# A change to a kernel

A Trainium2 kernel in raw Bass. Each change is traced through the code before it is run; then its result is given, and at the end why.

## The inputs

From the reference program:

~~~python
kernel_name = 'mk_dlrm_tower_d1_rec_r8_3b22b2'
~~~

The reference program's inputs, by name, type and shape:

~~~text
dense_ctx: float32 [2048, 16]
ids: int32 [2048, 27]
tbl_0: float32 [1000, 128]
tbl_1: float32 [12500, 128]
tbl_2: float32 [1250, 128]
tbl_3: float32 [125000, 128]
tbl_4: float32 [12500, 128]
tbl_5: float32 [1000, 128]
tbl_6: float32 [1000, 128]
tbl_7: float32 [12500, 128]
tbl_8: float32 [1250, 128]
tbl_9: float32 [12500, 128]
tbl_10: float32 [1250, 128]
tbl_11: float32 [12500, 128]
tbl_12: float32 [12500, 128]
tbl_13: float32 [12500, 128]
tbl_14: float32 [1250, 128]
tbl_15: float32 [1000, 128]
tbl_16: float32 [12500, 128]
tbl_17: float32 [12500, 128]
tbl_18: float32 [1000, 128]
tbl_19: float32 [1000, 128]
tbl_20: float32 [1000, 128]
tbl_21: float32 [1000, 128]
tbl_22: float32 [1000, 128]
tbl_23: float32 [1000, 128]
tbl_24: float32 [1000, 128]
tbl_25: float32 [1000, 128]
tbl_26: float32 [1000, 128]
W_top1: float32 [3823, 512]
b_top1: float32 [512]
W_top2: float32 [512, 256]
b_top2: float32 [256]
W_top3: float32 [256, 1]
~~~

## The kernel

This version passes the check below.

~~~python
import concourse.bass as bass
from concourse import mybir
from contextlib import ExitStack
def dlrm_tower_kernel(nc, dense_ctx, ids, tables, w_top1, b_top1, w_top2, b_top2, w_top3, out):
    fp32 = mybir.dt.float32
    fp32r = mybir.dt.float32r
    i32 = mybir.dt.int32
    ALU = mybir.AluOpType
    ACT = mybir.ActivationFunctionType
    P = 128
    BATCH, NF = ids.shape
    D = tables[0].shape[1]
    NCTX = dense_ctx.shape[1]
    K1, H1 = w_top1.shape
    H2 = w_top2.shape[1]
    TILES = BATCH // P
    NPAIR = NF * (NF - 1) // 2
    NCOL = NPAIR + NCTX + 1
    assert D == P and K1 == NF * D + NCOL - 1 and H1 == 512 and BATCH % P == 0
    GF = 4
    GROUPS = [list(range(f, min(f + GF, NF))) for f in range(0, NF, GF)]
    NG = len(GROUPS)
    COL_CHUNKS = [(c, min(P, NCOL - c)) for c in range(0, NCOL, P)]
    NCC = len(COL_CHUNKS)
    FULL = NCOL // P
    REST = NCOL - FULL * P
    W1_CHUNKS = NF + NCC
    K2 = H1 // P
    PER = H1 // H2
    W_CHUNKS = W1_CHUNKS + K2 // PER
    STAGES = 6
    Q = 32
    NJ = P // Q
    GE = NF + 1
    XW = 2 * GE
    QB = 2
    UNIT = 2 * QB
    UNITS = Q // UNIT
    ctx = ExitStack()
    with ctx:
        def sb(name, shape, dt=fp32):
            return ctx.enter_context(nc.sbuf_tensor(name, shape, dt))
        def ps(name, shape):
            return ctx.enter_context(nc.psum_tensor(name, shape, fp32))
        def sem(name):
            return ctx.enter_context(nc.semaphore(name))
        w_hi = sb("w_hi", [P, W_CHUNKS, H1], fp32r)
        w_lo = sb("w_lo", [P, W_CHUNKS, H1], fp32r)
        emb_x = sb("emb_x", [P, 2, P, Q], fp32r)
        emb = sb("emb", [P, NF * D])
        g_buf = sb("g_buf", [P, 2 * Q * XW])
        gram = sb("gram", [P, NF, NF])
        cols = sb("cols", [P, NCOL])
        ctx_rows = sb("ctx_rows", [P, TILES, NCTX])
        cols_hi = sb("cols_hi", [P, NCC * P], fp32r)
        cols_lo = sb("cols_lo", [P, NCC * P], fp32r)
        h1 = sb("h1", [P, H1])
        h1_hi = sb("h1_hi", [P, H1], fp32r)
        h1_lo = sb("h1_lo", [P, H1], fp32r)
        h2 = sb("h2", [P, H2])
        b2_rows = sb("b2_rows", [P, H2])
        w3_rows = sb("w3_rows", [P, H2])
        ident = sb("ident", [P, P])
        idx = sb("idx", [P, TILES, NF], i32)
        y = sb("y", [P, TILES])
        g_raw = g_buf[:, 0:Q * XW].rearrange("p (q n) -> p q n", n=XW)
        g_turned = g_buf[:, Q * XW:2 * Q * XW].rearrange("p (n f) -> p n f", f=Q)
        stage = g_buf[:, 0:STAGES * H1].rearrange("p (s n) -> p s n", s=STAGES)
        ps_t = ps("ps_t", [P, 2, GF * P])
        ps_acc = ps("ps_acc", [P, 2, H1])
        ps_gram = ps("ps_gram", [P, 2, 512])
        ps_late = ps("ps_late", [P, 512])
        ps_h2 = ps("ps_h2", [P, 512])
        s_ids = sem("s_ids")
        s_ctx = sem("s_ctx")
        s_const = sem("s_const")
        s_w_raw = [sem(f"s_w_raw{s}") for s in range(STAGES)]
        s_gather = [sem(f"s_gather{g}") for g in range(NG)]
        s_zero = sem("s_zero")
        s_ident = sem("s_ident")
        s_pads = sem("s_pads")
        s_ones = sem("s_ones")
        s_w_hi = sem("s_w_hi")
        s_w_lo = sem("s_w_lo")
        s_pe_t = sem("s_pe_t")
        s_emb_hi = sem("s_emb_hi")
        s_emb_lo = sem("s_emb_lo")
        s_emb_mm = sem("s_emb_mm")
        s_gram = sem("s_gram")
        s_act_raw = sem("s_act_raw")
        s_dve_raw = sem("s_dve_raw")
        s_turned = sem("s_turned")
        s_sum = sem("s_sum")
        s_cols = sem("s_cols")
        s_cols_t = sem("s_cols_t")
        s_cols_hi = sem("s_cols_hi")
        s_cols_lo = sem("s_cols_lo")
        s_acc = sem("s_acc")
        s_h1 = sem("s_h1")
        s_h1_t = sem("s_h1_t")
        s_h1_hi = sem("s_h1_hi")
        s_h1_lo = sem("s_h1_lo")
        s_l2 = sem("s_l2")
        s_h2 = sem("s_h2")
        s_y = sem("s_y")
        s_stored = sem("s_stored")
        def emb_part(part, f):
            return emb_x[:, part, :, f]
        def group_part(part, g):
            return emb_x[:, part, :, GROUPS[g][0]:GROUPS[g][-1] + 1]
        def turned_bank(n, g):
            return ps_t[:, n % 2, 0:GF * P].rearrange("p (b f) -> p b f", f=GF)[:, :, 0:len(GROUPS[g])]
        def gram_weights(q):
            return emb_x[:, 0, NJ * q:NJ * (q + 1), :].rearrange("p j f -> p (j f)")
        def gram_stream(q):
            return emb_x[:, :, NJ * q:NJ * (q + 1), 0:GE].rearrange("p x j f -> p j x f")
        def raw_blocks(j, k):
            rows = slice(j * Q, (j + 1) * Q)
            source = ps_gram[rows, :, 0:QB * NJ * XW].rearrange("p b (q n) -> p b q n", q=QB)
            target = g_raw[rows, k * UNIT:(k + 1) * UNIT, :].rearrange("p (b q) n -> p b q n", q=QB)
            return target, source[:, :, :, j * XW:(j + 1) * XW]
        block = ctx.enter_context(nc.Block())
        @block.sync
        def _(sp):
            def load_weights(c):
                s = c % STAGES
                if c >= STAGES:
                    sp.wait_ge(s_w_lo, c - STAGES + 1)
                if c < W1_CHUNKS:
                    rows = min(P, K1 - c * P)
                    sp.dma_start(stage[0:rows, s, :],
                                 w_top1[c * P:c * P + rows, :]).then_inc(s_w_raw[s], 16)
                    if rows < P:
                        sp.dma_start(stage[rows:rows + 1, s, :],
                                     b_top1.rearrange("(o n) -> o n", o=1)).then_inc(s_w_raw[s], 16)
                else:
                    k = (c - W1_CHUNKS) * PER
                    sp.dma_start(stage[:, s, :].rearrange("p (k n) -> p k n", k=PER),
                                 w_top2[k * P:(k + PER) * P, :].rearrange("(k p) n -> p k n", p=P)
                                 ).then_inc(s_w_raw[s], 16)
            sp.dma_start(idx[:, :, :].rearrange("p t f -> p (t f)"),
                         ids.rearrange("(p t) f -> p (t f)", t=TILES)).then_inc(s_ids, 16)
            for c in range(W_CHUNKS):
                load_weights(c)
            rows = dense_ctx.rearrange("(q j t) c -> j q (t c)", j=NJ, t=TILES)
            for j in range(NJ):
                sp.dma_start(ctx_rows[j * Q:(j + 1) * Q, :, :].rearrange("p t c -> p (t c)"),
                             rows[j, :, :]).then_inc(s_ctx, 16)
            sp.wait_ge(s_y, TILES)
            sp.dma_start(out.rearrange("(p t) o -> p (t o)", t=TILES),
                         y[:, :]).then_inc(s_stored, 16)
            sp.wait_ge(s_stored, 16)
        @block.gpsimd
        def _(pool):
            pool.memset(ident[:, :], 0.0).then_inc(s_zero, 1)
            pool.wait_ge(s_zero, 1)
            pool.affine_select(out=ident[:, :], in_=ident[:, :], compare_op=ALU.not_equal, fill=1.0,
                               base=0, pattern=[[-1, P]], channel_multiplier=1).then_inc(s_ident, 1)
            pool.wait_ge(s_ids, 16)
            for t in range(TILES):
                for g in range(NG):
                    if t > 0:
                        pool.wait_ge(s_pe_t, NG * (t - 1) + g + 1)
                    for f in GROUPS[g]:
                        pool.indirect_dma_start(
                            out=emb[:, f * D:(f + 1) * D], out_offset=None, in_=tables[f],
                            in_offset=bass.IndirectOffsetOnAxis(ap=idx[:, t, f:f + 1], axis=0)
                        ).then_inc(s_gather[g], 16)
        @block.tensor
        def _(pe):
            def turn_group(t, g):
                n = NG * t + g
                pe.wait_ge(s_gather[g], (t + 1) * 16 * len(GROUPS[g]))
                if n >= 2:
                    pe.wait_ge(s_emb_lo, n - 1)
                for i, f in enumerate(GROUPS[g]):
                    last = pe.transpose(turned_bank(n, g)[:, :, i], emb[:, f * D:(f + 1) * D],
                                        ident[:, :])
                last.then_inc(s_pe_t, 1)
            def split_product(acc, x_hi, x_lo, c, lo, hi, start, stop):
                rows = x_hi.shape[0]
                pe.matmul(acc, x_hi, w_hi[0:rows, c, lo:hi], start=start, stop=False)
                pe.matmul(acc, x_hi, w_lo[0:rows, c, lo:hi], start=False, stop=False)
                return pe.matmul(acc, x_lo, w_hi[0:rows, c, lo:hi], start=False, stop=stop)
            def multiply(t, f):
                g = f // GF
                if f == 0 and t >= 2:
                    pe.wait_ge(s_h1, t - 1)
                if f == GROUPS[g][0]:
                    pe.wait_ge(s_emb_lo, NG * t + g + 1)
                    if t == 0:
                        pe.wait_ge(s_w_lo, GROUPS[g][-1] + 1)
                last = split_product(ps_acc[:, t % 2, :], emb_part(0, f), emb_part(1, f), f, 0, H1,
                                     start=(f == 0), stop=False)
                if f == GROUPS[g][-1]:
                    last.then_inc(s_emb_mm, 1)
            def multiply_group(t, g):
                for f in GROUPS[g]:
                    multiply(t, f)
            def gram_unit(t, k):
                if k == 0:
                    pe.wait_ge(s_emb_lo, NG * t + NG)
                    if t == 0:
                        pe.wait_ge(s_pads, 1)
                if UNITS * t + k > 0:
                    pe.wait_ge(s_act_raw, UNITS * t + k)
                    pe.wait_ge(s_dve_raw, UNITS * t + k)
                for i in range(UNIT):
                    q = k * UNIT + i
                    last = pe.matmul(
                        ps_gram[:, i // QB, (i % QB) * NJ * XW:(i % QB + 1) * NJ * XW],
                        gram_weights(q), gram_stream(q), start=True, stop=True)
                last.then_inc(s_gram, 1)
            def turn_columns(t):
                pe.wait_ge(s_cols, t + 1)
                if t == 0:
                    pe.wait_ge(s_ones, 1)
                for n, (c, k) in enumerate(COL_CHUNKS):
                    turned = ps_late[0:k, n * P:(n + 1) * P].rearrange("p (q j) -> p j q", j=NJ)
                    last = pe.transpose(turned, cols[:, c:c + k], ident[:, :])
                last.then_inc(s_cols_t, 1)
            def multiply_columns(t):
                pe.wait_ge(s_cols_hi, t + 1)
                pe.wait_ge(s_cols_lo, t + 1)
                if t == 0:
                    pe.wait_ge(s_w_lo, W_CHUNKS)
                for n, (c, k) in enumerate(COL_CHUNKS):
                    last = split_product(ps_acc[:, t % 2, :], cols_hi[0:k, n * P:(n + 1) * P],
                                         cols_lo[0:k, n * P:(n + 1) * P], NF + n, 0, H1,
                                         start=False, stop=(n == NCC - 1))
                last.then_inc(s_acc, 1)
            def turn_h1(t):
                pe.wait_ge(s_h1, t + 1)
                for k in range(K2):
                    last = pe.transpose(ps_late[:, k * P:(k + 1) * P], h1[:, k * P:(k + 1) * P],
                                        ident[:, :])
                last.then_inc(s_h1_t, 1)
            def layer_2(t):
                pe.wait_ge(s_h1_hi, t + 1)
                pe.wait_ge(s_h1_lo, t + 1)
                if t > 0:
                    pe.wait_ge(s_h2, t)
                for k in range(K2):
                    last = split_product(ps_h2[:, 0:H2], h1_hi[:, k * P:(k + 1) * P],
                                         h1_lo[:, k * P:(k + 1) * P], W1_CHUNKS + k // PER,
                                         (k % PER) * H2, (k % PER + 1) * H2,
                                         start=(k == 0), stop=(k == K2 - 1))
                last.then_inc(s_l2, 1)
            BEFORE_UNIT = [2, 2, 1, 1, 1, 2, 1, 1]
            assert len(BEFORE_UNIT) == UNITS and sum(BEFORE_UNIT) == NF - 4 * GF
            pe.wait_ge(s_ident, 1)
            turn_group(0, 0)
            turn_group(0, 1)
            for t in range(TILES):
                multiply_group(t, 0)
                turn_group(t, 2)
                multiply_group(t, 1)
                turn_group(t, 3)
                multiply_group(t, 2)
                if t > 0:
                    turn_columns(t - 1)
                turn_group(t, 4)
                if t > 0:
                    multiply_columns(t - 1)
                multiply_group(t, 3)
                turn_group(t, 5)
                if t > 0:
                    turn_h1(t - 1)
                turn_group(t, 6)
                f = 4 * GF
                for k in range(UNITS):
                    for _ in range(BEFORE_UNIT[k]):
                        multiply(t, f)
                        f += 1
                    gram_unit(t, k)
                    if t + 1 < TILES and k in (4, 6):
                        turn_group(t + 1, (k - 4) // 2)
                if t > 0:
                    layer_2(t - 1)
            t = TILES - 1
            turn_columns(t)
            multiply_columns(t)
            turn_h1(t)
            layer_2(t)
        @block.scalar
        def _(act):
            def split_weights(c):
                rows = P if c != W1_CHUNKS - 1 else REST
                loads = c // STAGES + 1 + (c == W1_CHUNKS - 1)
                act.wait_ge(s_w_raw[c % STAGES], 16 * loads)
                act.activation(w_hi[0:rows, c, :], stage[0:rows, c % STAGES, :],
                               ACT.Copy).then_inc(s_w_hi, 1)
            def split_group(t, g):
                n = NG * t + g
                act.wait_ge(s_pe_t, n + 1)
                if t > 0:
                    act.wait_ge(s_emb_mm, n - NG + 1)
                    act.wait_ge(s_gram, UNITS * t)
                act.activation(group_part(0, g), turned_bank(n, g),
                               ACT.Copy).then_inc(s_emb_hi, 1)
            def split_columns(t):
                act.wait_ge(s_cols_t, t + 1)
                if t > 0:
                    act.wait_ge(s_acc, t)
                act.activation(cols_hi[:, 0:FULL * P], ps_late[:, 0:FULL * P], ACT.Copy)
                act.activation(cols_hi[0:REST, FULL * P:NCC * P], ps_late[0:REST, FULL * P:NCC * P],
                               ACT.Copy).then_inc(s_cols_hi, 1)
            def relu_h1(t):
                act.wait_ge(s_acc, t + 1)
                if t > 0:
                    act.wait_ge(s_h1_t, t)
                act.activation(h1[:, :], ps_acc[:, t % 2, :], ACT.Relu).then_inc(s_h1, 1)
            def split_h1(t):
                act.wait_ge(s_h1_t, t + 1)
                if t > 0:
                    act.wait_ge(s_l2, t)
                act.activation(h1_hi[:, :], ps_late[:, :], ACT.Copy).then_inc(s_h1_hi, 1)
            def take_blocks(t, k):
                act.wait_ge(s_gram, UNITS * t + k + 1)
                if k == 0:
                    if t == 0:
                        act.wait_ge(s_w_lo, W_CHUNKS)
                    else:
                        act.wait_ge(s_turned, t)
                for j in (0, 1):
                    target, source = raw_blocks(j, k)
                    last = act.activation(target, source, ACT.Copy)
                last.then_inc(s_act_raw, 1)
            act.dma_start(b2_rows[:, :], b_top2.partition_broadcast(P)).then_inc(s_const, 16)
            act.dma_start(w3_rows[:, :],
                          w_top3.rearrange("k o -> (k o)").partition_broadcast(P)
                          ).then_inc(s_const, 16)
            for t in range(TILES):
                for g in range(NG):
                    if t == 0:
                        for c in GROUPS[g]:
                            split_weights(c)
                    split_group(t, g)
                    if t > 0 and g == 3:
                        split_columns(t - 1)
                    if t > 0 and g == 4:
                        relu_h1(t - 1)
                    if t > 0 and g == 5:
                        split_h1(t - 1)
                if t == 0:
                    for c in range(NF, W_CHUNKS):
                        split_weights(c)
                for k in range(UNITS):
                    take_blocks(t, k)
            split_columns(TILES - 1)
            relu_h1(TILES - 1)
            split_h1(TILES - 1)
        @block.vector
        def _(dve):
            def split_weights(c):
                rows = P if c != W1_CHUNKS - 1 else REST
                dve.wait_ge(s_w_hi, c + 1)
                dve.tensor_tensor(w_lo[0:rows, c, :], stage[0:rows, c % STAGES, :],
                                  w_hi[0:rows, c, :].bitcast(fp32),
                                  ALU.subtract).then_inc(s_w_lo, 1)
            def split_group(t, g):
                n = NG * t + g
                dve.wait_ge(s_emb_hi, n + 1)
                dve.tensor_tensor(group_part(1, g), turned_bank(n, g),
                                  group_part(0, g).bitcast(fp32),
                                  ALU.subtract).then_inc(s_emb_lo, 1)
            def take_blocks(t, k):
                dve.wait_ge(s_gram, UNITS * t + k + 1)
                if t == 0 and k == 0:
                    dve.wait_ge(s_w_lo, W_CHUNKS)
                for j in (2, 3):
                    target, source = raw_blocks(j, k)
                    last = dve.tensor_copy(target, source)
                last.then_inc(s_dve_raw, 1)
            def turn_blocks(t):
                dve.wait_ge(s_act_raw, UNITS * (t + 1))
                dve.wait_ge(s_dve_raw, UNITS * (t + 1))
                dve.transpose(g_turned.rearrange("p n f -> p (n f)"),
                              g_raw.rearrange("p q n -> p n q")).then_inc(s_turned, 1)
            def add_parts(t):
                dve.wait_ge(s_turned, t + 1)
                dve.tensor_tensor(gram[:, :, :], g_turned[:, 0:NF, 0:NF],
                                  g_turned[:, GE:GE + NF, 0:NF], ALU.add).then_inc(s_sum, 1)
            def pack_pairs(t, f_from, f_to):
                if f_from == 0:
                    dve.wait_ge(s_sum, t + 1)
                    if t == 0:
                        dve.wait_ge(s_ctx, 16 * NJ)
                    else:
                        dve.wait_ge(s_cols_t, t)
                    dve.tensor_copy(cols[:, NPAIR:NPAIR + NCTX], ctx_rows[:, t, :])
                for f in range(f_from, f_to):
                    c = f * (NF - 1) - f * (f - 1) // 2
                    last = dve.tensor_tensor(cols[:, c:c + NF - 1 - f], gram[:, f + 1:NF, f],
                                             g_turned[:, GE + f, f + 1:NF], ALU.add)
                if f_to == NF - 1:
                    last.then_inc(s_cols, 1)
            def split_columns(t):
                dve.wait_ge(s_cols_hi, t + 1)
                dve.tensor_tensor(cols_lo[:, 0:FULL * P], ps_late[:, 0:FULL * P],
                                  cols_hi[:, 0:FULL * P].bitcast(fp32), ALU.subtract)
                rest = slice(FULL * P, NCC * P)
                dve.tensor_tensor(cols_lo[0:REST, rest], ps_late[0:REST, rest],
                                  cols_hi[0:REST, rest].bitcast(fp32),
                                  ALU.subtract).then_inc(s_cols_lo, 1)
            def split_h1(t):
                dve.wait_ge(s_h1_hi, t + 1)
                dve.tensor_tensor(h1_lo[:, :], ps_late[:, :], h1_hi[:, :].bitcast(fp32),
                                  ALU.subtract).then_inc(s_h1_lo, 1)
            def layer_3(t):
                if t == 0:
                    dve.wait_ge(s_const, 32)
                dve.wait_ge(s_l2, t + 1)
                dve.tensor_tensor(h2[:, :], ps_h2[:, 0:H2], b2_rows[:, :],
                                  ALU.add).then_inc(s_h2, 1)
                dve.wait_ge(s_h2, t + 1)
                dve.scalar_tensor_tensor(out=h2[:, :], in0=h2[:, :], scalar=0.0,
                                         in1=w3_rows[:, :], op0=ALU.max, op1=ALU.mult,
                                         accum_out=y[:, t:t + 1]).then_inc(s_y, 1)
            dve.memset(emb_x[:, :, :, NF:Q].bitcast(fp32), 0.0).then_inc(s_pads, 1)
            dve.memset(cols[:, NCOL - 1:NCOL], 1.0).then_inc(s_ones, 1)
            for t in range(TILES):
                for g in range(NG):
                    if t == 0:
                        for c in GROUPS[g]:
                            split_weights(c)
                    split_group(t, g)
                    if t > 0:
                        if g == 0:
                            turn_blocks(t - 1)
                        if g == 1:
                            add_parts(t - 1)
                            pack_pairs(t - 1, 0, 10)
                        if g == 2:
                            pack_pairs(t - 1, 10, NF - 1)
                            if t > 1:
                                layer_3(t - 2)
                        if g == 3:
                            split_columns(t - 1)
                        if g == 5:
                            split_h1(t - 1)
                if t == 0:
                    for c in range(NF, W_CHUNKS):
                        split_weights(c)
                for k in range(UNITS):
                    take_blocks(t, k)
            t = TILES - 1
            turn_blocks(t)
            add_parts(t)
            pack_pairs(t, 0, NF - 1)
            split_columns(t)
            layer_3(t - 1)
            split_h1(t)
            layer_3(t)
N_TABLES = 27
_INS = (["dense_ctx", "ids"] + [f"tbl_{i}" for i in range(N_TABLES)]
        + ["W_top1", "b_top1", "W_top2", "b_top2", "W_top3"])
def kernel(**inputs):
    import numpy as np
    import concourse.bacc as bacc
    from concourse.bass_utils import run_bass_kernel_spmd
    nc = bacc.Bacc("TRN2", target_bir_lowering=False, num_devices=1)
    arrays, aps = {}, {}
    for name in _INS:
        a = np.ascontiguousarray(inputs[name])
        arrays[f"in_{name}"] = a
        aps[name] = nc.dram_tensor(f"in_{name}", a.shape, mybir.dt.from_np(a.dtype),
                                   kind="ExternalInput").ap()
    batch = inputs["ids"].shape[0]
    out = nc.dram_tensor("out", (batch, 1), mybir.dt.float32, kind="ExternalOutput").ap()
    dlrm_tower_kernel(nc, aps["dense_ctx"], aps["ids"], [aps[f"tbl_{i}"] for i in range(N_TABLES)],
                      aps["W_top1"], aps["b_top1"], aps["W_top2"], aps["b_top2"], aps["W_top3"], out)
    r = run_bass_kernel_spmd(nc, [arrays], core_ids=[0])
    return r.results[0]["out"]
~~~

## The check

Each version is built for the chip and then run in the instruction-level simulator with its race detector on. The run must end, and the outputs must be finite and agree with the reference within bounds. A version can fail by a data race, a semaphore race, a deadlock, NaN or inf, wrong values, a read of memory that it has not written, or a refusal by the build. The simulator fills memory that was never written with NaN and refuses most reads of bytes that still belong to an earlier tile.

## Change 1, to the kernel above

~~~diff
--- before.py
+++ after.py
@@ -34,8 +34,8 @@
     GE = NF + 1
     XW = 2 * GE
     QB = 2
-    UNIT = 2 * QB
-    UNITS = Q // UNIT
+    UNITS = Q // QB
+    BANKS = 3
     ctx = ExitStack()
     with ctx:
         def sb(name, shape, dt=fp32):
@@ -68,9 +68,8 @@
         stage = g_buf[:, 0:STAGES * H1].rearrange("p (s n) -> p s n", s=STAGES)
         ps_t = ps("ps_t", [P, 2, GF * P])
         ps_acc = ps("ps_acc", [P, 2, H1])
-        ps_gram = ps("ps_gram", [P, 2, 512])
+        ps_gram = ps("ps_gram", [P, BANKS, 512])
         ps_late = ps("ps_late", [P, 512])
-        ps_h2 = ps("ps_h2", [P, 512])
         s_ids = sem("s_ids")
         s_ctx = sem("s_ctx")
         s_const = sem("s_const")
@@ -114,11 +113,11 @@
             return emb_x[:, 0, NJ * q:NJ * (q + 1), :].rearrange("p j f -> p (j f)")
         def gram_stream(q):
             return emb_x[:, :, NJ * q:NJ * (q + 1), 0:GE].rearrange("p x j f -> p j x f")
-        def raw_blocks(j, k):
+        def raw_blocks(t, j, k):
             rows = slice(j * Q, (j + 1) * Q)
-            source = ps_gram[rows, :, 0:QB * NJ * XW].rearrange("p b (q n) -> p b q n", q=QB)
-            target = g_raw[rows, k * UNIT:(k + 1) * UNIT, :].rearrange("p (b q) n -> p b q n", q=QB)
-            return target, source[:, :, :, j * XW:(j + 1) * XW]
+            bank = (UNITS * t + k) % BANKS
+            source = ps_gram[rows, bank, 0:QB * NJ * XW].rearrange("p (q n) -> p q n", q=QB)
+            return g_raw[rows, k * QB:(k + 1) * QB, :], source[:, :, j * XW:(j + 1) * XW]
         block = ctx.enter_context(nc.Block())
         @block.sync
         def _(sp):
@@ -202,17 +201,20 @@
                     pe.wait_ge(s_emb_lo, NG * t + NG)
                     if t == 0:
                         pe.wait_ge(s_pads, 1)
-                if UNITS * t + k > 0:
-                    pe.wait_ge(s_act_raw, UNITS * t + k)
-                    pe.wait_ge(s_dve_raw, UNITS * t + k)
-                for i in range(UNIT):
-                    q = k * UNIT + i
+                n = UNITS * t + k
+                if n >= BANKS:
+                    pe.wait_ge(s_act_raw, n - BANKS + 1)
+                    pe.wait_ge(s_dve_raw, n - BANKS + 1)
+                for i in range(QB):
+                    q = k * QB + i
                     last = pe.matmul(
-                        ps_gram[:, i // QB, (i % QB) * NJ * XW:(i % QB + 1) * NJ * XW],
+                        ps_gram[:, n % BANKS, i * NJ * XW:(i + 1) * NJ * XW],
                         gram_weights(q), gram_stream(q), start=True, stop=True)
                 last.then_inc(s_gram, 1)
             def turn_columns(t):
                 pe.wait_ge(s_cols, t + 1)
+                if t > 0:
+                    pe.wait_ge(s_h2, t)
                 if t == 0:
                     pe.wait_ge(s_ones, 1)
                 for n, (c, k) in enumerate(COL_CHUNKS):
@@ -238,15 +240,13 @@
             def layer_2(t):
                 pe.wait_ge(s_h1_hi, t + 1)
                 pe.wait_ge(s_h1_lo, t + 1)
-                if t > 0:
-                    pe.wait_ge(s_h2, t)
                 for k in range(K2):
-                    last = split_product(ps_h2[:, 0:H2], h1_hi[:, k * P:(k + 1) * P],
+                    last = split_product(ps_late[:, 0:H2], h1_hi[:, k * P:(k + 1) * P],
                                          h1_lo[:, k * P:(k + 1) * P], W1_CHUNKS + k // PER,
                                          (k % PER) * H2, (k % PER + 1) * H2,
                                          start=(k == 0), stop=(k == K2 - 1))
                 last.then_inc(s_l2, 1)
-            BEFORE_UNIT = [2, 2, 1, 1, 1, 2, 1, 1]
+            BEFORE_UNIT = [2, 1, 1, 0, 1, 1, 0, 1, 1, 0, 1, 1, 0, 1, 0, 0]
             assert len(BEFORE_UNIT) == UNITS and sum(BEFORE_UNIT) == NF - 4 * GF
             pe.wait_ge(s_ident, 1)
             turn_group(0, 0)
@@ -273,8 +273,8 @@
                         multiply(t, f)
                         f += 1
                     gram_unit(t, k)
-                    if t + 1 < TILES and k in (4, 6):
-                        turn_group(t + 1, (k - 4) // 2)
+                    if t + 1 < TILES and k in (8, 12):
+                        turn_group(t + 1, (k - 8) // 4)
                 if t > 0:
                     layer_2(t - 1)
             t = TILES - 1
@@ -323,7 +323,7 @@
                     else:
                         act.wait_ge(s_turned, t)
                 for j in (0, 1):
-                    target, source = raw_blocks(j, k)
+                    target, source = raw_blocks(t, j, k)
                     last = act.activation(target, source, ACT.Copy)
                 last.then_inc(s_act_raw, 1)
             act.dma_start(b2_rows[:, :], b_top2.partition_broadcast(P)).then_inc(s_const, 16)
@@ -369,7 +369,7 @@
                 if t == 0 and k == 0:
                     dve.wait_ge(s_w_lo, W_CHUNKS)
                 for j in (2, 3):
-                    target, source = raw_blocks(j, k)
+                    target, source = raw_blocks(t, j, k)
                     last = dve.tensor_copy(target, source)
                 last.then_inc(s_dve_raw, 1)
             def turn_blocks(t):
@@ -411,7 +411,7 @@
                 if t == 0:
                     dve.wait_ge(s_const, 32)
                 dve.wait_ge(s_l2, t + 1)
-                dve.tensor_tensor(h2[:, :], ps_h2[:, 0:H2], b2_rows[:, :],
+                dve.tensor_tensor(h2[:, :], ps_late[:, 0:H2], b2_rows[:, :],
                                   ALU.add).then_inc(s_h2, 1)
                 dve.wait_ge(s_h2, t + 1)
                 dve.scalar_tensor_tensor(out=h2[:, :], in0=h2[:, :], scalar=0.0,
~~~

### Trace

1. The diff, hunk by hunk.
 - Constants: `UNIT` goes, `UNITS = Q // QB` becomes 32 // 2 = 16, and `BANKS = 3` is new.
 - PSUM: `ps_gram` grows from two banks to three; `ps_h2` goes.
 - `raw_blocks(t, j, k)`: one bank per unit, two `q` per unit.
 - `gram_unit`: waits lag by `BANKS`; the bank is `n % BANKS`.
 - `turn_columns`: gains `pe.wait_ge(s_h2, t)` for t > 0.
 - `layer_2`: loses that wait and writes `ps_late[:, 0:H2]`.
 - `BEFORE_UNIT` has 16 entries; the next tile's first turns come at k = 8 and 12.
 - ACT and DVE `take_blocks`: pass `t`.
 - `layer_3`: reads `ps_late[:, 0:H2]`.

2. Constants and names. `UNIT` was used only in `raw_blocks` and `gram_unit`, and both are rewritten. `BEFORE_UNIT` sums to 2+1+1+0+1+1+0+1+1+0+1+1+0+1+0+0 = 11. With 27 tables, NF - 4·GF = 27 - 16 = 11, and the length is 16, so both halves of the assert hold. `(k - 8) // 4` gives groups 0 and 1. Closed.

3. PSUM space. `ps_t` takes 2 banks, `ps_acc` 2, `ps_gram` 3 and `ps_late` 1, which is 8 in all. The Trainium skill's PSUM page gives 8 banks per partition, so it fits exactly. One gram bank uses QB·NJ·XW = 2·4·56 = 448 of its 512 columns. Each matmul writes 224 columns inside one bank.

4. Do two `start=True` matmuls in one gram bank hurt each other? Each is a complete group of a single matmul on disjoint columns. The second clears bits, not data, as that PSUM page states, and nothing later accumulates onto the first. Closed.

5. Gram ring. At t=0, units 0, 1, 2 take banks 0, 1, 2 without a wait. Unit 3 takes bank 0 and waits `s_act_raw >= 1` and `s_dve_raw >= 1`, meaning unit 0 has been read. Unit 15 waits for 13, so unit 12, also in bank 0, has been read. At t=1, k=0, n=16 uses bank 1 and waits for 14, which covers unit 13 (13 % 3 = 1). The readers use `(UNITS * t + k) % BANKS` and wait `s_gram >= UNITS * t + k + 1`, the same n. The increments sit on the second of each pair of reads, and each of these queues is strict FIFO.

6. Does a bank collide between readers? ACT takes j = 0, 1 (partitions 0–63), DVE takes j = 2, 3 (64–127). These are different quadrants, while PE writes another bank or one whose readers have been waited for. Targets `g_raw[rows, 2k:2k+2, :]` tile the 32 `q` over 16 units, and source and target are both [32, 2, 56]. `turn_blocks` waits for 16·(t+1) from each engine, and `split_group` waits `s_gram >= 16·t` before reusing `emb_x`. Both follow the new `UNITS`.

7. Lifetimes in `ps_late`. The cycle is: columns turned, read by both `split_columns`; h1 turned, read by both `split_h1`; layer 2 accumulated, read by `layer_3`.
 - `turn_h1(t)` follows `multiply_columns(t)` on PE, which waited for `s_cols_hi` and `s_cols_lo` at t+1.
 - `layer_2(t)` waits for `s_h1_hi` and `s_h1_lo` at t+1, so the turned h1 is finished with. Its first matmul has start=True, so stale bits are cleared before accumulation.
 - `layer_3(t)` waits `s_l2 >= t + 1`.
 - `turn_columns(t)` waits `s_h2 >= t`, so `layer_3(t-1)` has read the sum.
 No access in this chain lacks an order. The remaining question is whether each wait can be met.

8. The new wait inside the loop. `turn_columns(t-1)` at tile t needs `s_h2 >= t - 1`, the increment of `layer_3(t-2)`. DVE issues this in the `g == 2` branch of tile t, after `pack_pairs(t - 1, 10, NF - 1)`. That branch needs `split_group(t, 2)`, fed by `turn_group(t, 2)`, which PE issues before `turn_columns(t-1)`. `layer_3(t-2)` itself needs `s_l2 >= t - 1`, from `layer_2(t-2)` at the end of tile t-1. For example, at t=2 PE waits `s_h2 >= 1`, and DVE raises it with `layer_3(0)` at g=2, before its `split_columns(1)` at g=3. All met inside the loop.

9. The tail. With T = TILES, PE leaves the loop after `layer_2(T-2)`, so `s_l2` reaches T-1. PE then issues `turn_columns(T-1)`, which waits `s_cols >= T` and `s_h2 >= T - 1`. The second needs `layer_3(T-2)`.
 - The last in-loop call on DVE is `layer_3(t - 2)` at t = T-1, which is `layer_3(T-3)`. So `s_h2` stands at T-2 when DVE leaves the loop.
 - DVE's tail is `turn_blocks(t)`, `add_parts(t)`, `pack_pairs(t, 0, NF - 1)`, `split_columns(t)`, `layer_3(t - 1)`, `split_h1(t)`, `layer_3(t)`. The diff leaves this order alone.
 Can DVE reach `layer_3(T-2)`? `pack_pairs` raises `s_cols` to T. Next, `split_columns(T-1)` does `dve.wait_ge(s_cols_hi, t + 1)`, that is T.

10. Following `s_cols_hi`. Its T-th increment comes from ACT's tail `split_columns(TILES - 1)`, which first does `act.wait_ge(s_cols_t, t + 1)`, that is T. The T-th `s_cols_t` increment is on the last transpose of PE's `turn_columns(T-1)`. PE is held there at `s_h2 >= T - 1`. So PE waits for DVE's `layer_3(T-2)`, DVE waits before it for ACT's `split_columns(T-1)`, and ACT waits for PE. The cycle is closed and nothing else increments `s_h2`.

11. Does any T escape? With T=2, `s_h2` is 0, since `layer_3` runs in the loop only for t > 1, and PE needs 1. With T=3, `layer_3(0)` has made it 1 and PE needs 2. T=1 would skip the new wait, but the tail's `layer_3(t - 1)` would then be `layer_3(-1)`, which writes `y[:, -1:0]`, so the passing kernel implies T ≥ 2. In the original, `turn_columns` had no such wait; `layer_2(T-1)` held it later, after `split_columns` had released DVE to `layer_3(T-2)`.

12. Remaining place: does the shallower ring stall PE earlier? At t=0, unit 3 needs ACT and DVE past `s_w_lo >= W_CHUNKS`. Those weight splits need only DMA loads and each other, not later PE work. Closed.

13. Weighing. Space, operands, the gram ring and the `ps_late` ordering hold. The one fault is the tail cycle: `turn_columns(T-1)` at `s_h2`, DVE `split_columns(T-1)` at `s_cols_hi`, ACT at `s_cols_t`. It follows from program order on every schedule, and no race or wrong value is found ahead of it. The forecast is a run that stops with PE, ACT and DVE waiting on each other after the last tile's gram units.

Verdict before the run: it deadlocks (chance of passing: 2 in 100).

### Result

The version deadlocked.

~~~text
DeadlockException: Deadlock detected!
simulate(): machine quiescent with 18 timeline(s) still parked — deadlock:
  Core 0: PE waits for DVE, DVE waits for ACT, ACT waits for PE.
  Core 0: PE is stuck at I-5177 (Matmult, kernel.py:222): s_h2 (Sem141) 
~~~

## Trying a fix

Steps 9 and 10 found this cycle: PE at `s_h2` (Sem141), DVE waiting for ACT, ACT for PE. I-5177, a Matmult at line 222, is likely the first transpose of `turn_columns(T-1)`; the message is cut after Sem141. DVE's tail must issue `layer_3(t - 1)` before `split_columns(t)`.

~~~diff
--- before.py
+++ after.py
@@ -449,6 +449,6 @@
             add_parts(t)
             pack_pairs(t, 0, NF - 1)
+            layer_3(t - 1)
             split_columns(t)
-            layer_3(t - 1)
             split_h1(t)
             layer_3(t)
~~~

`layer_3(T-2)` needs only `s_l2 >= T - 1`, which `layer_2(T-2)` raises before PE reaches the tail, so `s_h2` gets to T-1 and `turn_columns(T-1)` can start. The wait that protects `ps_late` stays, no count changes, and PSUM remains at 8 banks. The loop already uses this order at g = 2 and 3. The remaining risk is a fault in the gram ring's code that the deadlock hid; the recount finds none. Chance of passing: 94 in 100.

The patched version passed the check.

The run confirms that moving `layer_3(t - 1)` ahead of `split_columns(t)` lets the program end with agreeing outputs; the patched version was not run on a chip. It cures the fault. The new tail order is no extra constraint, because the shared `ps_late` already requires that read first, so no part of the change is given up. The loop needs no mending. If T is 2, `layer_3(T-2)` is `layer_3(0)`, which needs not only `s_l2` but also `s_const`; the two loads at the head of ACT's program raise that. The hunks counted back place the transpose at line 222.

## Why change 1 failed

The rule comes from the code: a wait must not depend on an increment queued behind something that the waiting engine blocks. Before the change, the wait on `s_h2` stood in `layer_2`, after `turn_columns`, and layer 2 had its own `ps_h2`, so DVE's tail order was safe. A chip would hang too, since the same queues and semaphores form the cycle (not run).

The trace in hindsight. The forecast was right, and steps 9 and 10 decided it. Two steps hold slips that do not touch the forecast. Step 2 misses a third use of `UNIT`, in `UNITS = Q // UNIT`, which the diff also rewrites. Step 12 calls the ring shallower, although the old code held unit 1 until unit 0 was read and the new one lets three units go before a ring wait; its weight splits also queue behind `split_group(0, g)`, so they need earlier PE turns, though no later PE work. Recounted: the entries' sum of 11 against 27 - 16, 16 units, 8 banks, 448 columns, n = 16 in bank 1 waiting for 14. The deadlock on `s_h2` also confirms T ≥ 2 in step 11, since that wait exists in `turn_columns` only for t > 0. The patched version keeps the ring and the shared `ps_late`, which bears out the closings in steps 3 to 8 as far as the simulator goes.

To carry over. When a wait is moved earlier on one engine, replay the tail after the loop as well as the loop body, and check that the awaited increment is not queued behind work that needs something the waiting engine issues only after that wait.
